# A change to a kernel

A Trainium2 kernel in raw Bass. Each change is traced through the code before it is run; then its result is given, and at the end why.

## The inputs

From the reference program:

~~~python
kernel_name = 'mk_vit_tower_d1_tok_img512_r4_b901d8'
~~~

The reference program's inputs, by name, type and shape:

~~~text
x: float32 [4, 3, 224, 224]
L0_tok_W: float32 [128, 48]
L0_tok_b: float32 [128]
L0_tok_cls: float32 [1, 1, 128]
L0_attn_Wq: float32 [128, 128]
L0_attn_bq: float32 [128]
L0_attn_Wk: float32 [128, 128]
L0_attn_bk: float32 [128]
L0_attn_Wv: float32 [128, 128]
L0_attn_bv: float32 [128]
L0_attn_Wa: float32 [1, 128]
L0_attn_ba: float32 [1]
L0_attn_Wb: float32 [1, 128]
L0_attn_bb: float32 [1]
L0_attn_cwq: float32 [128, 1, 4]
L0_attn_cbq: float32 [128]
L0_attn_cwk: float32 [128, 1, 4]
L0_attn_cbk: float32 [128]
L0_attn_cwv: float32 [128, 1, 4]
L0_attn_cbv: float32 [128]
L0_attn_norm_w: float32 [128]
L0_attn_Wg: float32 [128, 128]
L0_attn_bg: float32 [128]
L0_attn_Wo: float32 [128, 128]
L0_attn_bo: float32 [128]
L0_ffn_gfc1_w: float32 [128, 128]
L0_ffn_gfc1_b: float32 [128]
L0_ffn_gfc2_w: float32 [8, 128]
L0_ffn_gfc2_b: float32 [8]
L0_ffn_W1: float32 [512, 128]
L0_ffn_b1: float32 [512]
L0_ffn_W2: float32 [128, 512]
L0_ffn_b2: float32 [128]
L0_ffn_ln_g: float32 [128]
L0_ffn_ln_b: float32 [128]
L0_ffn_tv_W1: float32 [8, 512, 128]
L0_ffn_tv_b1: float32 [8, 512]
L0_ffn_tv_W2: float32 [8, 128, 512]
L0_ffn_tv_b2: float32 [8, 128]
L0_ffn_tv_ln_g: float32 [8, 128]
L0_ffn_tv_ln_b: float32 [8, 128]
~~~

## The kernel

This version passes the check below. Parts that the changes do not touch are left out, as marked.

~~~python
import concourse.bass as bass
from concourse import mybir
from contextlib import ExitStack
F32 = mybir.dt.float32
BF16 = mybir.dt.bfloat16
ALU = mybir.AluOpType
ACT = mybir.ActivationFunctionType
AX = mybir.AxisListType
NB = 4
IMG, PATCH = 224, 4
GRID = IMG // PATCH
TOK = GRID * GRID + 1
D = 128
C = 128
STEPS = -(-TOK // C)
LAST = TOK - C * (STEPS - 1)
PIX = 3 * PATCH * PATCH
KX = PIX + 3
TAPS = 4
HIST = TAPS - 1
LEVELS = 7
EPS = 1e-5
F = 512
FB = F // D
NE = 8
LN_MERGE = 0.03
GROUP = 4
GROUPS = STEPS // GROUP
UNITS = GROUPS + 1
def need(engine, semaphore, value):
    if not isinstance(value, int) or value > 0:
        engine.wait_ge(semaphore, value)
def apart(engine):
    engine.nop(nofuse=True)
def vit_tower(nc, x, tok_WT, tok_b, tok_cls, WqT, bq, WkT, bk, WvT, bv, WaT, ba, WbT, bb, cwqT, cbq, cwkT, cbk,
# ... lines 36 to 38 left out
    with ctx:
        def sb(name, shape, dt=F32):
            return ctx.enter_context(nc.sbuf_tensor(name, shape, dt))
        def sem(name):
            return ctx.enter_context(nc.semaphore(name))
# ... lines 44 to 55 left out
        SA = sb("SA", [D, 516])
        SB = sb("SB", [D, 512])
# ... lines 58 to 64 left out
        work = sb("work", [D, 25420])
        offset = [0]
        def tile(n, *shape):
            at = offset[0]
            offset[0] += n
            t = work[:, at:at + n]
            if len(shape) == 2:
                return t.rearrange("p (a c) -> p a c", a=shape[0])
            if len(shape) == 3:
                return t.rearrange("p (a b c) -> p a b c", a=shape[0], b=shape[1])
            return t
        xt = [tile(NB * C, NB, C) for _ in range(2)]
        XW = HIST + C
# ... lines 78 to 93 left out
        Y = [tile(NB * C, NB, C) for _ in range(2)]
        X = [tile(NB * C, NB, C) for _ in range(2)]
# ... lines 96 to 135 left out
        bank = [ctx.enter_context(nc.psum_tensor(f"bank{i}", [D, 512], F32)) for i in range(8)]
        blk_ps, X_ps, small_ps = bank[0], bank[2], bank[7]
        def by4(t):
            return t[:, :].rearrange("p (b c) -> p b c", b=NB)
        def by32(t):
            return t[:, 0:NB * 32].rearrange("p (b c) -> p b c", b=NB)
        def by64(t):
            return t[:, 0:NB * 64].rearrange("p (b c) -> p b c", b=NB)
# ... lines 144 to 260 left out
        def half(t, b, k, second):
            m = 1 << k
            if b is None:
                return t.rearrange("p b (n h m) -> p b n h m", h=2, m=m)[:, :, :, second, :]
            return t[:, b, :].rearrange("p (n h m) -> p n h m", h=2, m=m)[:, :, second, :]
        def on(j, lag):
            return not isinstance(j, int) or 0 <= j + lag < STEPS
        first, last = -2, STEPS + 1
        LOOP = (4, STEPS - 3)
        assert (LOOP[1] - LOOP[0]) % 2 == 0
        def iterations(engine, body):
            for j in range(first, LOOP[0]):
                body(j, j % 2)
            with engine.Fori(LOOP[0], LOOP[1] - 1, 2) as j:
                body(j, 0)
                body(j + 1, 1)
            for j in range(LOOP[1], last + 1):
                body(j, j % 2)
        DVE_PRO = 18
        LE, LF, LI, LC, LH = 2, 1, 0, -1, -2
        block = ctx.enter_context(nc.Block())
        def row1(v):
            return v.rearrange("(a n) -> a n", a=1)
        def col1(v):
            return v.rearrange("(p a) -> p a", a=1)
# ... lines 286 to 297 left out
        W_IN = 16 * len(weights_early)
        ffn = make_ffn(nc, ctx, sb, sem, work, locals())
        @block.sync
        def _(sp):
            sp.wait_ge(We_zero, 1)
            for dst, src in weights_early:
                sp.dma_start(dst, src).then_inc(w_in, 16)
            ffn["load"](sp)
            ffn["sync"](sp)
# ... lines 307 to 407 left out
        def _(pool):
# ... lines 409 to 457 left out
            def body(j, par):
# ... lines 459 to 465 left out
                if on(j, LE):
                    s = j + LE
                    if not isinstance(s, int) or s > 0:
                        pool.wait_ge(xs_ready, s)
                        need(pool, q_ps, s - 1)
                        need(pool, xs_shifted, s - 1)
                        apart(pool)
                        nc.gpsimd.tensor_copy(xs[par][0:KX, :, 0:HIST], xs[p][0:KX, :, C:XW]).then_inc(hist_ready, 1)
                    else:
                        nc.gpsimd.memset(xs[par][0:KX, :, 0:HIST], 0.0).then_inc(hist_ready, 1)
                if on(j, LH):
# ... lines 477 to 479 left out
                    apart(pool)
                    nc.gpsimd.tensor_scalar(var2e[:, :], mv2[:, :, 1], EPS, None, ALU.add).then_inc(var2e_ready, 1)
                    pool.wait_ge(var2e_ready, s + 1)
                    need(pool, ln2_kept, s)
                    nc.gpsimd.tensor_tensor(rstd2[:, :], var2e[:, :], half_neg[:, :], ALU.pow).then_inc(rstd2_ready, 1)
                if on(j, LE):
# ... lines 486 to 488 left out
                    apart(pool)
                    nc.gpsimd.tensor_scalar(var1e[:, :], mv1[:, :, 1], EPS, None, ALU.add).then_inc(var1e_ready, 1)
                    pool.wait_ge(var1e_ready, s + 1)
                    need(pool, rmask_done, s)
# ... lines 493 to 524 left out
                if on(j, LH):
                    s = j + LH
                    pool.wait_ge(relu_ready, s + 1)
                    need(pool, gate_summed, s)
                    n = LAST if isinstance(s, int) and s == STEPS - 1 else C
                    nc.gpsimd.tensor_tensor(gate_sum[:, :, 0:n], gate_sum[:, :, 0:n], relu_h[:, :, 0:n],
                                            ALU.add).then_inc(gate_summed, 1)
# ... lines 532 to 547 left out
        def _(dve):
            done = [0]
            def step_done(ins):
                done[0] += 1
                ins.then_inc(pro_dve, 1)
                dve.wait_ge(pro_dve, done[0])
# ... lines 554 to 559 left out
            step_done(nc.vector.tensor_reduce(wsum[0:KX, :], We[0:KX, :], AX.X, ALU.add))
            step_done(nc.vector.tensor_scalar(wmean[0:KX, :], wsum[0:KX, :], 1.0 / D, None, ALU.mult))
            step_done(nc.vector.memset(Wc, 0.0))
            step_done(nc.vector.tensor_scalar(Wc[0:KX, :], We[0:KX, :], wmean[0:KX, :], None, ALU.subtract))
            step_done(nc.vector.tensor_scalar(Wo_T[:, :], nat[:, 0, :], nw_col, None, ALU.mult))
            step_done(nc.vector.tensor_copy(gfc1_T[:, :], nat[:, 1, :]))
            step_done(nc.vector.memset(WcT, 0.0))
# ... lines 567 to 573 left out
            for dst, taps in ((SA, bank[0]), (SB, bank[1])):
                step_done(nc.vector.tensor_tensor(dst[:, 0:256], taps[:, 0:256], fold[:, 0:256], ALU.mult))
                dst_q = dst[:, 386:514] if dst is SA else dst[:, 384:512]
                step_done(nc.vector.tensor_tensor(dst_q, taps[:, 256:384], fold[:, 384:512], ALU.mult))
            step_done(nc.vector.tensor_tensor(SA[:, 0:256], bank[2][:, 0:256], SA[:, 0:256], ALU.add))
# ... lines 579 to 592 left out
            def body(j, par):
                p = 1 - par
                def new_blocks(k):
                    if not on(j, LI):
                        return
                    s = j + LI
# ... lines 599 to 602 left out
                    elif k == 5:
                        for r in (32, 96):
                            ins = nc.vector.tensor_copy(N5[r:r + 32], by32(blk_ps)[r:r + 32])
                        ins.then_inc(blk_ready, 1)
                    else:
                        m = 1 << k
                        nc.vector.tensor_tensor(half(newblk[k], None, k, 0), by64(blk_ps).rearrange("p b (n m) -> p b n m", m=m),
                                                masks[:, k, :].unsqueeze(1).broadcast_to([D, NB, 64]).rearrange("p b (n m) -> p b n m", m=m),
                                                ALU.mult).then_inc(blk_ready, 1)
                def grow(k):
                    if not on(j, LI):
                        return
                    s = j + LI
                    dve.wait_ge(Xps_done, 6 * s + k)
                    x = half(X[par], None, k, 1)
                    nc.vector.tensor_tensor(x, by64(X_ps).rearrange("p b (n m) -> p b n m", m=1 << k), x, ALU.add).then_inc(X_ready, 1)
                    dve.wait_ge(X_ready, 5 * s + k + 1)
                    nc.vector.transpose(Y[par].rearrange("p b c -> p (b c)"), X[par].rearrange("p b c -> p (b c)")).then_inc(Y_ready, 1)
# ... lines 621 to 684 left out
                if on(j, LF):
                    s = j + LF
                    dve.wait_ge(expo_ready, s + 1)
                    need(dve, ab_ready, s)
                    nc.vector.tensor_scalar(expo1[:, :], expo[:, :], 1.0, None, ALU.add).then_inc(expo1_ready, 1)
                    dve.wait_ge(expo1_ready, s + 1)
                    need(dve, g_ps, s)
# ... lines 692 to 702 left out
                if on(j, LF):
# ... lines 704 to 709 left out
                    need(dve, knorm_ready, s)
                    nc.vector.tensor_scalar(kn2[:, :], ssk[:, :], 1e-24, None, ALU.max).then_inc(kn2_ready, 1)
                    dve.wait_ge(vsum_ready, s + 1)
                    need(dve, vt_ready, s)
                    nc.vector.tensor_scalar(vmean[:, :], vsum[:, :], 1.0 / D, None, ALU.mult).then_inc(vmean_ready, 1)
                    dve.wait_ge(kn2_ready, s + 1)
                    nc.vector.reciprocal(rk2[:, :], kn2[:, :]).then_inc(rk2_ready, 1)
# ... lines 717 to 777 left out
                if on(j, LF):
# ... lines 779 to 783 left out
                    for b in range(NB):
                        ins = nc.vector.tensor_scalar(kd[p][:, b, :], kvg[p][:, b, 0:D], cdecay[:, b, C - 1:C], None, ALU.mult)
                    ins.then_inc(kd_ready, 1)
                    dve.wait_ge(knorm_ready, s + 1)
# ... lines 788 to 800 left out
        def _(pe):
# ... lines 802 to 806 left out
            pe.wait_ge(pro_dve, 8)
            mm(bank[5][:, :], WcT, rhs_all[:, 0:512], start=True, stop=False)
            mm(bank[5][:, :], onehot2, bias_row[:, 0:512], start=False, stop=True)
            mm(bank[6][:, 0:2], WcT, rhs_all[:, 512:514], start=True, stop=False)
            mm(bank[6][:, 0:2], onehot2, bias_row[:, 512:514], start=False, stop=True).then_inc(pro_pe, 1)
            mm(bank[0][:, 0:384], selA, cwT, start=True, stop=True)
            mm(bank[1][:, 0:384], selB, cwT, start=True, stop=True)
# ... lines 814 to 816 left out
            def body(j, par):
                p = 1 - par
                F_, I_, C_, H_, E_ = on(j, LF), on(j, LI), on(j, LC), on(j, LH), on(j, LE)
                s1, s0, c, h, e = j + LF, j + LI, j + LC, j + LH, j + LE
                def level_blocks(k):
                    if not I_:
                        return
                    if k <= 5:
                        pe.wait_ge(Y_ready, 5 * s0 + k)
                    else:
                        pe.wait_ge(Y5_ready, s0 + 1)
                    need(pe, blk_ready, 6 * s0 + k - 1)
                    if k >= 5:
                        apart(pe)
                    for b in range(NB):
                        if k < 5:
                            ins = mm(by64(blk_ps)[:, b], Bm[par][:, b, :], half(Y[par], b, k, 0), start=True, stop=True)
                        elif k == 5:
                            for r in (0, 64):
                                ins = mm(by32(blk_ps)[r + 32:r + 64, b], Bm[par][r:r + 32, b, r + 32:r + 64],
                                         Y[par][r:r + 32, b, r:r + 32], start=True, stop=True)
                        else:
                            ins = mm(by64(blk_ps)[64:128, b], Bm[par][0:64, b, 64:128], Y[par][0:64, b, 0:64], start=True, stop=True)
                    ins.then_inc(blk_ps_done, 1)
                def level_update(k):
                    if not I_:
                        return
                    pe.wait_ge(blk_ready, 6 * s0 + k)
# ... lines 845 to 856 left out
                    for b in range(NB):
                        if k < 5:
                            ins = mm(by64(X_ps)[:, b], newblk[k][:, b, :], half(X[par], b, k, 1), start=True, stop=True)
                        elif k == 5:
                            for r in (0, 64):
                                ins = mm(by32(X_ps)[r:r + 32, b], N5[r + 32:r + 64, b, :],
                                         X[par][r + 32:r + 64, b, r + 32:r + 64], start=True, stop=True)
                        else:
                            ins = mm(by64(X_ps)[0:64, b], N6[64:128, b, :], X[par][64:128, b, 64:128], start=True, stop=True)
                    ins.then_inc(Xps_done, 1)
                def kvg_rows(b):
                    t = bank[4 - b % 2]
                    mm(t[:, 0:386], xs[p][:, b, HIST:XW], SA[:, 0:386], start=True, stop=False)
                    mm(t[:, 0:256], xs[p][:, b, 1:1 + C], SB[:, 0:256], start=False, stop=True).then_inc(kvg_ps, 1)
                level_blocks(1)
                if C_:
# ... lines 873 to 903 left out
                if C_:
                    need(pe, h1_ready, c)
                    for b in range(NB):
                        ins = mm(by4(bank[6])[:, b, :], qT[p][:, b, :], state[:, b, :], start=True, stop=True)
                    ins.then_inc(qm_ps, 1)
                level_update(3)
                if F_:
                    pe.wait_ge(kvg_ready, NB * s1 + 2)
                    kvg_rows(3)
                if F_:
                    pe.wait_ge(kvg_ready, NB * s1 + 3)
                    mm(bank[4][:, :], SA[:, 386:514], xs[p][:, :, HIST:XW], start=True, stop=False)
                    mm(bank[4][:, :], SB[:, 384:512], xs[p][:, :, 1:1 + C], start=False, stop=True).then_inc(q_ps, 1)
                level_blocks(4)
                if C_:
                    pe.wait_ge(Zn_ready, c + 1)
                    pe.wait_ge(QMs_ready, c + 1)
                    for b in range(NB):
                        ins = mm(by4(bank[6])[:, b, :], Pm[p][:, b, :], Zn[:, b, :], start=True, stop=True)
                    ins.then_inc(pz_ps, 1)
                level_update(4)
                if C_:
                    for b in range(NB):
                        ins = mm(by4(bank[5])[:, b, :], kd[p][:, b, :], Zn[:, b, :], start=True, stop=True)
                    ins.then_inc(dm_ps, 1)
                if F_:
                    pe.wait_ge(kvg_ready, NB * s1 + 4)
                    for b in range(NB):
                        ins = tr(by4(bank[3])[:, b, :], kvg[p][:, b, 0:D], ident[:, :])
                    ins.then_inc(kT_ps, 1)
                if F_:
                    pe.wait_ge(ab_ready, s1 + 1)
                    pe.wait_ge(qT_ready, s1 + 1)
                    for b in range(NB):
                        ins = mm(by4(bank[4])[:, b, :], ab[:, b:b + 1].broadcast_to([D, D]), ident0[:, :], start=True, stop=True)
                    ins.then_inc(alpha_ps, 1)
                level_blocks(5)
                if H_:
                    pe.wait_ge(hn_ready, h + 1)
                    if C_:
                        pe.wait_ge(o_ready, c + 1)
                    for b in range(NB):
                        ins = tr(by4(bank[6])[:, b, :], hn[:, b, :], ident[:, :])
                    ins.then_inc(hnT_ps, 1)
                if F_:
                    pe.wait_ge(sqq_ready, s1 + 1)
                    need(pe, gs_ready, s1)
                    for b in range(NB):
                        ins = mm(small_ps[:, 8 + b:9 + b], sq_q[:, b, :], ones[:, 0:1], start=True, stop=True)
                    ins.then_inc(qq_ps, 1)
                level_update(5)
                if F_:
                    pe.wait_ge(kT_ready, s1 + 1)
                    pe.wait_ge(decay_ready, s1 + 1)
                    for b in range(NB):
                        ins = mm(by4(bank[4])[:, b, :], kT[p][:, b, :], kT[p][:, b, :], start=True, stop=True)
                    ins.then_inc(kk_ps, 1)
                if F_:
                    for b in range(NB):
                        ins = mm(by4(bank[3])[:, b, :], kT[p][:, b, :], qT[p][:, b, :], start=True, stop=True)
                    ins.then_inc(kq_ps, 1)
                level_blocks(6)
                if H_:
                    pe.wait_ge(hnT_ready, h + 1)
                    if C_:
                        pe.wait_ge(state_ready, c + 1)
                    mm(bank[5][:, :], gfc1_T[:, :], hnT.rearrange("p b c -> p (b c)"), start=True, stop=True).then_inc(gf_ps, 1)
                if F_:
                    pe.wait_ge(glast_ready, s1 + 1)
                    pe.wait_ge(qn2_ready, s1 + 1)
                    for b in range(NB):
                        mm(small_ps[:, 16 + b:17 + b], decay[0:1, b, :], ab[0:1, b:b + 1], start=True, stop=True)
                    mm(small_ps[:, 20:24], ones[0:1, :], glast[:, :], start=True, stop=True).then_inc(g_ps, 1)
                level_update(6)
                if E_:
                    pe.wait_ge(rmat_ready, e + 1)
                    need(pe, Y5_ready, s0 + 1)
                    for b in range(NB):
                        ins = mm(by4(bank[1])[0:KX, b, :], rmat[:, b, :], ident[:, :], start=True, stop=True)
                    ins.then_inc(rb_ps, 1)
                if C_:
                    pe.wait_ge(og_ready, c + 1)
                    pe.wait_ge(state_ready, c + 1)
                    need(pe, relu_ready, h + 1)
                    for b in range(NB):
                        ins = tr(by4(bank[5])[:, b, :], og[:, b, :], ident[:, :])
                    ins.then_inc(ogT_ps, 1)
                if C_:
                    pe.wait_ge(ogT_ready, c + 1)
                    need(pe, hnT_ready, h + 1)
                    pe.wait_ge(o_ready, c + 1)
                    for b in range(NB):
                        ins = mm(by4(bank[6])[:, b, :], ogT[:, b, :], Wo_T[:, :], start=True, stop=True)
                    ins.then_inc(wo_ps, 1)
            iterations(pe, body)
            ffn["tensor"](pe)
def make_ffn(nc, ctx, sb, sem, work, A):
    bank, h1buf, ln2, ident, ones = A["bank"], A["h1buf"], A["ln2"], A["ident"], A["ones"]
    gate_sum, by4 = A["gate_sum"], A["by4"]
    W1, b1, W2, b2, out = A["W1"], A["b1"], A["W2"], A["b2"], A["out"]
    tv_W1, tv_b1, tv_W2, tv_b2 = A["tv_W1"], A["tv_b1"], A["tv_W2"], A["tv_b2"]
    at = [0]
    def tile(*shape):
        n = 1
        for k in shape:
            n *= k
        t = work[:, at[0]:at[0] + n]
        at[0] += n
        if len(shape) == 2:
            t = t.rearrange("p (a c) -> p a c", a=shape[0])
        if len(shape) == 3:
            t = t.rearrange("p (a b c) -> p a b c", a=shape[0], b=shape[1])
        return t
    w1T = [tile(FB, D) for _ in range(2)]
    w2T = [tile(FB, D) for _ in range(2)]
    b2mix = tile(NB, D)
    ghT = [tile(GROUP, C) for _ in range(2)]
    hid = [tile(GROUP * C) for _ in range(FB)]
    fhn = [tile(GROUP, D) for _ in range(2)]
    fhnb = [tile(GROUP, D) for _ in range(2)]
    res = tile(GROUP, D)
    nrm = tile(GROUP, D)
    y = [tile(GROUP, D) for _ in range(2)]
    assert at[0] <= A["attention_end"] - 2 * NB * D
    tv1 = sb("tv1", [D, NE, FB, D])
    tv2 = sb("tv2", [D, NE, FB, D])
    w1nat = sb("w1nat", [D, FB, D])
    w2nat = sb("w2nat", [D, FB, D])
    tvb1 = sb("tvb1", [NE, F])
    tvb2 = sb("tvb2", [NE, D])
    tvln = sb("tvln", [NE, 2, D])
    ln_rows = sb("ln_rows", [1, 3, D])
    merge_w = sb("merge_w", [NE, 2, D])
    lng_lnb = sb("lng_lnb", [D, 2, D])
    lng, lnb = lng_lnb[:, 0, :], lng_lnb[:, 1, :]
    b1nat = sb("b1nat", [D, FB])
    b1mix = sb("b1mix", [D, NB, FB])
    gh = sb("gh", [D, NB])
    ghm = sb("ghm", [D, NB])
    gfc2T = sb("gfc2T", [D, NE])
    gfc2b = sb("gfc2b", [D, NE])
    gfc2b_col = sb("gfc2b_col", [NE, 1])
    g_all = sb("g_all", [D, NB, NE])
    g_T = sb("g_T", [NE, NB])
    fst = sb("fst", [D, GROUP, 6])
    fmv = sb("fmv", [D, GROUP, 2])
    fve = sb("fve", [D, GROUP])
    frs = sb("frs", [D, GROUP])
    half_neg = A["half_neg"]
    fw_in = sem("fw_in")
    merge_set = sem("merge_set")
    ln_ps = sem("ln_ps")
    ln_ready = sem("ln_ready")
    gh_sum = sem("gh_sum")
    gh_ready = sem("gh_ready")
    g_ps2 = sem("g_ps2")
    g_ready = sem("g_ready")
    bias_ps = sem("bias_ps")
    mix_step = sem("mix_step")
    b1_ready = sem("b1_ready")
    b2_ready = sem("b2_ready")
    fhn_ready = sem("fhn_ready")
    fhnb_ready = sem("fhnb_ready")
    fhT_ps = sem("fhT_ps")
    fhT_ready = sem("fhT_ready")
    hid_ps = sem("hid_ps")
    hid_ready = sem("hid_ready")
    out_ps = sem("out_ps")
    res_ready = sem("res_ready")
    fst_done = sem("fst_done")
    fmv_ready = sem("fmv_ready")
    fve_ready = sem("fve_ready")
    frs_ready = sem("frs_ready")
    nrm_ready = sem("nrm_ready")
    y1 = sem("y1")
    y2 = sem("y2")
    y_ready = sem("y_ready")
    y_out = [sem("y_out0"), sem("y_out1")]
    def row1(v):
        return v.rearrange("(a n) -> a n", a=1)
    def row(v):
        return v.partition_broadcast(D)
    loads = [
        (tvln[:, 0, :], A["tv_ln_g"][:, :]), (tvln[:, 1, :], A["tv_ln_b"][:, :]),
        (ln_rows[:, 0, :], row1(A["ln_g"])), (ln_rows[:, 1, :], row1(A["ln_b"])), (ln_rows[:, 2, :], row1(b2)),
        (gfc2T[:, :], A["gfc2_wT"][:, :]), (gfc2b[:, :], row(A["gfc2_b"])),
        (gfc2b_col[:, :], A["gfc2_b"].rearrange("(p a) -> p a", a=1)),
        (w1nat[:, :, :].rearrange("p a c -> p (a c)"), W1[:, :]), (w2nat[:, :, :], W2.rearrange("(a p) d -> p a d", p=D)),
        (b1nat[:, :], b1[:, :]), (tvb1[:, :], tv_b1[:, :]), (tvb2[:, :], tv_b2[:, :]),
    ]
    loads += [(tv1[:, e].rearrange("p a c -> p (a c)"), tv_W1[e]) for e in range(NE)]
    loads += [(tv2[:, e], tv_W2[e].rearrange("(a p) d -> p a d", p=D)) for e in range(NE)]
    LOADED = 16 * len(loads)
    def units(engine, body, image_start=None):
        for b in range(NB):
            if image_start is not None:
                image_start(b)
            u0, par = b * UNITS, b % 2
            start = 0
            if b == 0:
                body(0, 0, 0, 0, GROUP, (0, 1, GROUP))
                body(0, 1, 1, 1, GROUP, (0, 2, GROUP))
                start = 2
            with engine.Fori(start, GROUPS - 3, 2) as g:
                body(b, g, u0 + g, par, GROUP, (b, g + 1, GROUP))
                body(b, g + 1, u0 + g + 1, 1 - par, GROUP, (b, g + 2, GROUP))
            body(b, GROUPS - 2, u0 + GROUPS - 2, par, GROUP, (b, GROUPS - 1, GROUP))
            body(b, GROUPS - 1, u0 + GROUPS - 1, 1 - par, GROUP, (b, GROUPS, 1))
            body(b, GROUPS, u0 + GROUPS, par, 1, (b + 1, 0, GROUP) if b + 1 < NB else None)
    def load(sp):
        for dst, src in loads:
            sp.dma_start(dst, src).then_inc(fw_in, 16)
    def sync(sp):
        def body(b, g, u, par, n, nxt):
            sp.wait_ge(y_ready, u + 1)
            if n == GROUP:
                dst = out[b, bass.ds(g * (GROUP * C), GROUP * C), :].rearrange("(t p) d -> p t d", p=C)
                sp.dma_start(dst, y[par][:, :, :]).then_inc(y_out[par], 16)
            else:
                sp.dma_start(out[b, (STEPS - 1) * C:TOK, :], y[par][0:LAST, 0, :]).then_inc(y_out[par], 16)
        units(sp, body)
        sp.wait_ge(y_out[0], 16 * (NB * UNITS // 2))
        sp.wait_ge(y_out[1], 16 * (NB * UNITS // 2))
    def vector_early(dve):
        nc.vector.memset(merge_w[:, 0, :], LN_MERGE)
        nc.vector.memset(merge_w[0:1, 1, :], 1.0 - NE * LN_MERGE).then_inc(merge_set, 1)
    def tensor_early(pe):
        pe.wait_ge(merge_set, 1)
        pe.wait_ge(fw_in, LOADED)
        for i in range(2):
            t = bank[4][:, i * D:(i + 1) * D]
            nc.tensor.matmul(t, merge_w[:, 0, :], tvln[:, i, :], start=True, stop=False)
            ins = nc.tensor.matmul(t, merge_w[0:1, 1, :], ln_rows[:, i, :], start=False, stop=True)
        ins.then_inc(ln_ps, 1)
    def mix(dve, b, e, first):
        n = 2 * NE * b + (0 if first else 2 * e + 2)
        if first:
            if b >= 2:
                dve.wait_ge(out_ps, UNITS * (b - 1))
        else:
            dve.wait_ge(mix_step, n)
        ex = bass.ds(e, 1)
        for t, tv, nat in ((w1T[b % 2], tv1, w1nat), (w2T[b % 2], tv2, w2nat)):
            nc.vector.scalar_tensor_tensor(t.rearrange("p a c -> p (a c)"), tv[:, ex, :, :].rearrange("p e a c -> p (e a c)"),
                                           g_all[:, b, ex], (nat[:, :, :] if first else t).rearrange("p a c -> p (a c)"),
                                           ALU.mult, ALU.add).then_inc(mix_step, 1)
    def vector(dve):
        def normed(b, g, u, par, n):
            need(dve, fhT_ps, u - 1)
            need(dve, fhnb_ready, u - 1)
            for t in range(n):
                s = g * GROUP + t
                st = ln2[:, bass.ds(s, 1), b, :].rearrange("p s m -> p (s m)")
                ins = nc.vector.tensor_scalar(fhn[par][:, t, :], h1buf[:, b, bass.ds(s, 1), :].rearrange("p s c -> p (s c)"),
                                              st[:, 0:1], st[:, 1:2], ALU.subtract, ALU.mult)
            ins.then_inc(fhn_ready, 1)
        dve.wait_ge(A["gate_summed"], STEPS)
        nc.vector.tensor_reduce(gh[:, :], gate_sum, AX.X, ALU.add).then_inc(gh_sum, 1)
        dve.wait_ge(gh_sum, 1)
        nc.vector.tensor_scalar(ghm[:, :], gh[:, :], 1.0 / TOK, None, ALU.mult).then_inc(gh_ready, 1)
        dve.wait_ge(A["og_ready"], STEPS)
        dve.wait_ge(A["ln2_kept"], STEPS)
        normed(0, 0, 0, 0, GROUP)
        dve.wait_ge(g_ps2, 1)
        dve.wait_ge(fw_in, LOADED)
        nc.vector.tensor_tensor(g_all[:, :, :], bank[0][:, 0:NB * NE].rearrange("p (b e) -> p b e", b=NB),
                                gfc2b[:, :].unsqueeze(1).broadcast_to([D, NB, NE]), ALU.add)
        nc.vector.tensor_scalar(g_T[:, :], bank[0][0:NE, 64:64 + NB], gfc2b_col[:, :], None, ALU.add).then_inc(g_ready, 1)
        dve.wait_ge(g_ready, 1)
        mix(dve, 0, NE - 1, True)
        for e in range(NE - 1):
            mix(dve, 0, e, False)
        dve.wait_ge(bias_ps, 1)
        nc.vector.tensor_tensor(b1mix[:, :, :], bank[6][:, 0:NB * FB].rearrange("p (f b) -> p b f", b=NB),
                                b1nat[:, :].unsqueeze(1).broadcast_to([D, NB, FB]), ALU.add).then_inc(b1_ready, 1)
        nc.vector.tensor_copy(b2mix, by4(bank[7])).then_inc(b2_ready, 1)
        def image_start(b):
            if b + 1 < NB:
                mix(dve, b + 1, NE - 1, True)
        def body(b, g, u, par, n, nxt):
            if nxt is not None:
                normed(nxt[0], nxt[1], u + 1, 1 - par, nxt[2])
            if b + 1 < NB:
                mix(dve, b + 1, g, False)
            dve.wait_ge(out_ps, u + 1)
            dve.wait_ge(fhnb_ready, u + 1)
            nc.vector.tensor_tensor(res[:, 0:n, :], by4(bank[2])[:, 0:n, :], fhnb[par][:, 0:n, :], ALU.add).then_inc(res_ready, 1)
            dve.wait_ge(res_ready, u + 1)
            for t in range(n):
                ins = nc.vector.bn_stats(fst[:, t, :], res[:, t, :])
            ins.then_inc(fst_done, 1)
            dve.wait_ge(fst_done, u + 1)
            apart(dve)
            for t in range(n):
                ins = nc.vector.bn_aggr(fmv[:, t, :], fst[:, t, :])
            ins.then_inc(fmv_ready, 1)
            dve.wait_ge(frs_ready, u + 1)
            need(dve, y1, u)
            for t in range(n):
                ins = nc.vector.tensor_scalar(nrm[:, t, :], res[:, t, :], fmv[:, t, 0:1], frs[:, t:t + 1], ALU.subtract, ALU.mult)
            ins.then_inc(nrm_ready, 1)
        units(dve, body, image_start)
    def scalar(act):
        act.wait_ge(ln_ps, 1)
        nc.scalar.copy(lng_lnb[:, :, :], bank[4][:, 0:2 * D].rearrange("p (a c) -> p a c", a=2)).then_inc(ln_ready, 1)
        act.wait_ge(A["gate_summed"], STEPS)
        act.wait_ge(A["wo_ps"], STEPS)
        def cols_out(u, par, n):
            act.wait_ge(fhT_ps, u + 1)
            need(act, hid_ps, FB * (u - 1))
            nc.scalar.copy(ghT[par][:, 0:n, :], by4(bank[3])[:, 0:n, :]).then_inc(fhT_ready, 1)
        cols_out(0, 0, GROUP)
        act.wait_ge(b1_ready, 1)
        def body(b, g, u, par, n, nxt):
            for f in range(FB):
                act.wait_ge(hid_ps, FB * u + f + 1)
                if f == 0:
                    need(act, out_ps, u)
                nc.scalar.activation(hid[f][:, 0:n * C], bank[(0, 1, 4, 5)[f]][:, 0:n * C], ACT.Relu, bias=b1mix[:, b, f:f + 1]).then_inc(hid_ready, 1)
            if nxt is not None:
                cols_out(u + 1, 1 - par, nxt[2])
        units(act, body)
    def gpsimd(pool):
        pool.wait_ge(b2_ready, 1)
        pool.wait_ge(ln_ready, 1)
        def body(b, g, u, par, n, nxt):
            pool.wait_ge(fhn_ready, u + 1)
            need(pool, res_ready, u - 1)
            nc.gpsimd.tensor_tensor(fhnb[par][:, 0:n, :], fhn[par][:, 0:n, :], b2mix[:, b, :].unsqueeze(1).broadcast_to([D, n, D]), ALU.add).then_inc(fhnb_ready, 1)
            pool.wait_ge(fmv_ready, u + 1)
            apart(pool)
            nc.gpsimd.tensor_scalar(fve[:, 0:n], fmv[:, 0:n, 1], EPS, None, ALU.add).then_inc(fve_ready, 1)
            pool.wait_ge(fve_ready, u + 1)
            need(pool, nrm_ready, u)
            nc.gpsimd.tensor_tensor(frs[:, 0:n], fve[:, 0:n], half_neg[:, 0:n], ALU.pow).then_inc(frs_ready, 1)
            pool.wait_ge(nrm_ready, u + 1)
            need(pool, y_out[par], (u - par) * 8)
            nc.gpsimd.tensor_tensor(y[par][:, 0:n, :], nrm[:, 0:n, :], lng.unsqueeze(1).broadcast_to([D, n, D]), ALU.mult).then_inc(y1, 1)
            pool.wait_ge(y1, u + 1)
            nc.gpsimd.tensor_tensor(y[par][:, 0:n, :], y[par][:, 0:n, :], lnb.unsqueeze(1).broadcast_to([D, n, D]), ALU.add).then_inc(y2, 1)
            pool.wait_ge(y2, u + 1)
            apart(pool)
            nc.gpsimd.tensor_tensor(y[par][:, 0:n, :], y[par][:, 0:n, :], h1buf[:, b, bass.ds(g * GROUP, n), :], ALU.add).then_inc(y_ready, 1)
        units(pool, body)
    def tensor(pe):
        mm, tr = nc.tensor.matmul, nc.tensor.transpose
        def to_cols(u, par, n):
            pe.wait_ge(fhn_ready, u + 1)
            need(pe, fhT_ready, u)
            for t in range(n):
                ins = tr(by4(bank[3])[:, t, :], fhn[par][:, t, :], ident[:, :])
            ins.then_inc(fhT_ps, 1)
        tensor_early(pe)
        pe.wait_ge(gh_ready, 1)
        for b in range(NB):
            mm(bank[0][:, b * NE:(b + 1) * NE], ghm[:, b:b + 1].broadcast_to([D, D]), gfc2T[:, :], start=True, stop=True)
        mm(bank[0][0:NE, 64:64 + NB], gfc2T[:, :], ghm[:, :], start=True, stop=True).then_inc(g_ps2, 1)
        to_cols(0, 0, GROUP)
        pe.wait_ge(g_ready, 1)
        for f in range(FB):
            mm(bank[6][:, f * NB:(f + 1) * NB], tvb1[:, f * D:(f + 1) * D], g_T[:, :], start=True, stop=True)
        for b in range(NB):
            mm(by4(bank[7])[:, b, :], g_T[:, b:b + 1].broadcast_to([NE, D]), tvb2[:, :], start=True, stop=False)
            ins = mm(by4(bank[7])[:, b, :], ones[0:1, :], ln_rows[:, 2, :], start=False, stop=True)
        ins.then_inc(bias_ps, 1)
        pe.wait_ge(ln_ready, 1)
        def body(b, g, u, par, n, nxt):
            pe.wait_ge(fhT_ready, u + 1)
            w1, w2 = w1T[b % 2], w2T[b % 2]
            def hidden(f):
                need(pe, hid_ready, FB * (u - 1) + f + 1)
                mm(bank[(0, 1, 4, 5)[f]][:, 0:n * C], w1[:, f, :], ghT[par][:, 0:n, :].rearrange("p t c -> p (t c)"), start=True, stop=True).then_inc(hid_ps, 1)
            def project(f):
                pe.wait_ge(hid_ready, FB * u + f + 1)
                if f == 0:
                    need(pe, res_ready, u)
                for t in range(n):
                    ins = mm(by4(bank[2])[:, t, :], hid[f][:, t * C:(t + 1) * C], w2[:, f, :], start=(f == 0 and t == 0),
                             stop=(f == FB - 1), skip_group_check=True)
                if f == FB - 1:
                    ins.then_inc(out_ps, 1)
            for f in range(FB):
                hidden(f)
            project(0)
            project(1)
            if nxt is not None:
                to_cols(u + 1, 1 - par, nxt[2])
            project(2)
            project(3)
        units(pe, body, lambda b: pe.wait_ge(mix_step, 2 * NE * (b + 1)))
    return {"sync": sync, "vector": vector, "scalar": scalar, "gpsimd": gpsimd, "tensor": tensor,
            "load": load, "vector_early": vector_early}
_INS = ['x'] + ['L0_tok_' + n for n in ('W', 'b', 'cls')] + ['L0_attn_' + n for n in (
    'Wq', 'bq', 'Wk', 'bk', 'Wv', 'bv', 'Wa', 'ba', 'Wb', 'bb', 'cwq', 'cbq', 'cwk', 'cbk', 'cwv', 'cbv', 'norm_w',
    'Wg', 'bg', 'Wo', 'bo')] + ['L0_ffn_' + n for n in (
        'gfc1_w', 'gfc1_b', 'gfc2_w', 'gfc2_b', 'W1', 'b1', 'W2', 'b2', 'ln_g', 'ln_b', 'tv_W1', 'tv_b1', 'tv_W2',
        'tv_b2', 'tv_ln_g', 'tv_ln_b')]
_TRANSPOSED = ['L0_tok_W'] + ['L0_attn_' + n for n in ('Wq', 'Wk', 'Wv', 'Wa', 'Wb', 'Wg', 'Wo')] + [
    'L0_ffn_gfc1_w', 'L0_ffn_gfc2_w', 'L0_ffn_W1', 'L0_ffn_W2']
def kernel(**inputs):
    import numpy as _np
    import concourse.bacc as _bacc
    from concourse import mybir as _mybir
    from concourse.bass_utils import run_bass_kernel_spmd as _run
    nc = _bacc.Bacc("TRN2", target_bir_lowering=False, num_devices=1)
    arrays, args = {}, []
    for name in _INS:
        a = _np.asarray(inputs[name])
        if name == 'x':
            a = a.reshape(NB, 3, GRID, PATCH, GRID, PATCH).transpose(1, 3, 5, 0, 2, 4).reshape(PIX, NB, GRID * GRID)
        elif name in _TRANSPOSED:
            a = a.T
        elif name in ('L0_ffn_tv_W1', 'L0_ffn_tv_W2'):
            a = a.transpose(0, 2, 1)
        elif name.startswith('L0_attn_cw'):
            a = a.reshape(D, TAPS).T
        elif name == 'L0_ffn_b1':
            a = a.reshape(FB, D).T
        a = _np.ascontiguousarray(a)
        arrays[f"in_{name}_dram"] = a
        args.append(nc.dram_tensor(f"in_{name}_dram", a.shape, _mybir.dt.from_np(a.dtype), kind="ExternalInput").ap())
    args.append(nc.dram_tensor("out_0_dram", (NB, TOK, D), _mybir.dt.float32, kind="ExternalOutput").ap())
    vit_tower(nc, *args)
    r = _run(nc, [arrays], core_ids=[0])
    return r.results[0]["out_0_dram"]
~~~

## The check

Each version is built for the chip and then run in the instruction-level simulator with its race detector on. The run must end, and the outputs must be finite and agree with the reference within bounds. A version can fail by a data race, a semaphore race, a deadlock, NaN or inf, wrong values, a read of memory that it has not written, or a refusal by the build. The simulator fills memory that was never written with NaN and refuses most reads of bytes that still belong to an earlier tile.

## Change 1, to the kernel above

~~~diff
--- before.py
+++ after.py
@@ -1101,20 +1101,21 @@
             u0, par = b * UNITS, b % 2
             start = 0
             if b == 0:
-                body(0, 0, 0, 0, GROUP, (0, 1, GROUP))
-                body(0, 1, 1, 1, GROUP, (0, 2, GROUP))
+                body(0, 0, 0, 0, GROUP, (0, 1, GROUP), (0, 2, GROUP))
+                body(0, 1, 1, 1, GROUP, (0, 2, GROUP), (0, 3, GROUP))
                 start = 2
             with engine.Fori(start, GROUPS - 3, 2) as g:
-                body(b, g, u0 + g, par, GROUP, (b, g + 1, GROUP))
-                body(b, g + 1, u0 + g + 1, 1 - par, GROUP, (b, g + 2, GROUP))
-            body(b, GROUPS - 2, u0 + GROUPS - 2, par, GROUP, (b, GROUPS - 1, GROUP))
-            body(b, GROUPS - 1, u0 + GROUPS - 1, 1 - par, GROUP, (b, GROUPS, 1))
-            body(b, GROUPS, u0 + GROUPS, par, 1, (b + 1, 0, GROUP) if b + 1 < NB else None)
+                body(b, g, u0 + g, par, GROUP, (b, g + 1, GROUP), (b, g + 2, GROUP))
+                body(b, g + 1, u0 + g + 1, 1 - par, GROUP, (b, g + 2, GROUP), (b, g + 3, GROUP))
+            later = ((b + 1, 0, GROUP), (b + 1, 1, GROUP)) if b + 1 < NB else (None, None)
+            body(b, GROUPS - 2, u0 + GROUPS - 2, par, GROUP, (b, GROUPS - 1, GROUP), (b, GROUPS, 1))
+            body(b, GROUPS - 1, u0 + GROUPS - 1, 1 - par, GROUP, (b, GROUPS, 1), later[0])
+            body(b, GROUPS, u0 + GROUPS, par, 1, later[0], later[1])
     def load(sp):
         for dst, src in loads:
             sp.dma_start(dst, src).then_inc(fw_in, 16)
     def sync(sp):
-        def body(b, g, u, par, n, nxt):
+        def body(b, g, u, par, n, nxt, nxt2):
             sp.wait_ge(y_ready, u + 1)
             if n == GROUP:
                 dst = out[b, bass.ds(g * (GROUP * C), GROUP * C), :].rearrange("(t p) d -> p t d", p=C)
@@ -1164,6 +1165,7 @@
         dve.wait_ge(A["og_ready"], STEPS)
         dve.wait_ge(A["ln2_kept"], STEPS)
         normed(0, 0, 0, 0, GROUP)
+        normed(0, 1, 1, 1, GROUP)
         dve.wait_ge(g_ps2, 1)
         dve.wait_ge(fw_in, LOADED)
         nc.vector.tensor_tensor(g_all[:, :, :], bank[0][:, 0:NB * NE].rearrange("p (b e) -> p b e", b=NB),
@@ -1180,13 +1182,10 @@
         def image_start(b):
             if b + 1 < NB:
                 mix(dve, b + 1, NE - 1, True)
-        def body(b, g, u, par, n, nxt):
-            if nxt is not None:
-                normed(nxt[0], nxt[1], u + 1, 1 - par, nxt[2])
-            if b + 1 < NB:
-                mix(dve, b + 1, g, False)
+        def body(b, g, u, par, n, nxt, nxt2):
             dve.wait_ge(out_ps, u + 1)
             dve.wait_ge(fhnb_ready, u + 1)
+            need(dve, nrm_ready, u)
             nc.vector.tensor_tensor(res[:, 0:n, :], by4(bank[2])[:, 0:n, :], fhnb[par][:, 0:n, :], ALU.add).then_inc(res_ready, 1)
             dve.wait_ge(res_ready, u + 1)
             for t in range(n):
@@ -1197,11 +1196,15 @@
             for t in range(n):
                 ins = nc.vector.bn_aggr(fmv[:, t, :], fst[:, t, :])
             ins.then_inc(fmv_ready, 1)
+            if nxt2 is not None:
+                normed(nxt2[0], nxt2[1], u + 2, par, nxt2[2])
             dve.wait_ge(frs_ready, u + 1)
             need(dve, y1, u)
             for t in range(n):
                 ins = nc.vector.tensor_scalar(nrm[:, t, :], res[:, t, :], fmv[:, t, 0:1], frs[:, t:t + 1], ALU.subtract, ALU.mult)
             ins.then_inc(nrm_ready, 1)
+            if b + 1 < NB:
+                mix(dve, b + 1, g, False)
         units(dve, body, image_start)
     def scalar(act):
         act.wait_ge(ln_ps, 1)
@@ -1214,7 +1217,7 @@
             nc.scalar.copy(ghT[par][:, 0:n, :], by4(bank[3])[:, 0:n, :]).then_inc(fhT_ready, 1)
         cols_out(0, 0, GROUP)
         act.wait_ge(b1_ready, 1)
-        def body(b, g, u, par, n, nxt):
+        def body(b, g, u, par, n, nxt, nxt2):
             for f in range(FB):
                 act.wait_ge(hid_ps, FB * u + f + 1)
                 if f == 0:
@@ -1224,18 +1227,22 @@
                 cols_out(u + 1, 1 - par, nxt[2])
         units(act, body)
     def gpsimd(pool):
-        pool.wait_ge(b2_ready, 1)
-        pool.wait_ge(ln_ready, 1)
-        def body(b, g, u, par, n, nxt):
+        def biased(b, u, par, n):
             pool.wait_ge(fhn_ready, u + 1)
             need(pool, res_ready, u - 1)
             nc.gpsimd.tensor_tensor(fhnb[par][:, 0:n, :], fhn[par][:, 0:n, :], b2mix[:, b, :].unsqueeze(1).broadcast_to([D, n, D]), ALU.add).then_inc(fhnb_ready, 1)
+        pool.wait_ge(b2_ready, 1)
+        pool.wait_ge(ln_ready, 1)
+        biased(0, 0, 0, GROUP)
+        def body(b, g, u, par, n, nxt, nxt2):
             pool.wait_ge(fmv_ready, u + 1)
             apart(pool)
             nc.gpsimd.tensor_scalar(fve[:, 0:n], fmv[:, 0:n, 1], EPS, None, ALU.add).then_inc(fve_ready, 1)
             pool.wait_ge(fve_ready, u + 1)
             need(pool, nrm_ready, u)
             nc.gpsimd.tensor_tensor(frs[:, 0:n], fve[:, 0:n], half_neg[:, 0:n], ALU.pow).then_inc(frs_ready, 1)
+            if nxt is not None:
+                biased(nxt[0], u + 1, 1 - par, nxt[2])
             pool.wait_ge(nrm_ready, u + 1)
             need(pool, y_out[par], (u - par) * 8)
             nc.gpsimd.tensor_tensor(y[par][:, 0:n, :], nrm[:, 0:n, :], lng.unsqueeze(1).broadcast_to([D, n, D]), ALU.mult).then_inc(y1, 1)
@@ -1267,7 +1274,7 @@
             ins = mm(by4(bank[7])[:, b, :], ones[0:1, :], ln_rows[:, 2, :], start=False, stop=True)
         ins.then_inc(bias_ps, 1)
         pe.wait_ge(ln_ready, 1)
-        def body(b, g, u, par, n, nxt):
+        def body(b, g, u, par, n, nxt, nxt2):
             pe.wait_ge(fhT_ready, u + 1)
             w1, w2 = w1T[b % 2], w2T[b % 2]
             def hidden(f):
~~~

### Trace

1. The hunks, in order.
 - `units`: each `body` gets a seventh argument `nxt2`, the unit two ahead. `later` is new.
 - `sync`: signature only.
 - `vector` prologue: `normed(0, 1, 1, 1, GROUP)` is added and writes `fhn[1]`, incrementing `fhn_ready`.
 - `vector` body, top: `normed(u + 1)` and `mix` are removed, and `need(dve, nrm_ready, u)` is added before the `res` write.
 - `vector` body, lower: `normed(..., u + 2, par, ...)` goes after `fmv_ready`; `mix` goes after `nrm_ready`.
 - `scalar`, `tensor`: signature only.
 - `gpsimd`: the `fhnb` add becomes `biased`, called for unit 0 in the prologue and for u + 1 after `frs_ready`.

2. Constants. TOK = 3137, STEPS = 25, GROUPS = 6, UNITS = 7. `Fori(start, 3, 2)` gives g = 0, 2 for b > 0 and g = 2 for b = 0, followed by static g = 4, 5, 6. Every `body` definition (sync, vector, scalar, gpsimd, tensor) takes seven arguments and every call passes seven.

3. Does `nxt2` name the right unit?
 - b = 0: g=0 gives 2 and g=1 gives 3. Loop g=2 gives 4, and its second half gives g+3 = 5.
 - g=4 gives (b, 6, 1). g=5 gives (b+1, 0). g=6 gives (b+1, 1).
 - Together with the prologue's 0 and 1, each unit is normalised exactly once, in order.
 - For b = 3, `later` is `(None, None)`, so g=5 and g=6 normalise nothing. Unit 27 (g=6) was normalised in unit 25's body. Total `fhn_ready` is 28.
 - Index bound: the largest loop value is g = 2, so s reaches 5*4+3 = 23, below 25. The exclusive end of 3 keeps the loop value at 2 at most.

4. Buffer parity of `normed(u + 2, par)`. It writes `fhn[par]`, last used by unit u. Its waits become `fhT_ps >= u + 1` and `fhnb_ready >= u + 1`. The readers of unit u's `fhn` are the transposes of `to_cols(u)`, whose last one makes `fhT_ps` u+1, and `biased(u)`, which makes `fhnb_ready` u+1. Both readers are covered. In the prologue, unit 1 asks for 0 and writes the untouched `fhn[1]`.

5. `fhn[1]` lies in `work`, over attention tiles, and is now written before `g_ps2`. By the tile order it spans columns 6144 to 6655. Could an attention read still be in flight?
 - Which attention tiles sit there is in left-out lines.
 - The write follows `dve.wait_ge(A["gate_summed"], STEPS)`, `og_ready` 25 and `ln2_kept` 25.
 - `gate_summed` 25 comes from Pool after `relu_ready` 25. The printed `gf_ps` matmul sits in the H stage at j = 26, behind `hn_ready` 25 and `hnT_ready` 25.
 - In PE's stream, that matmul follows every C-stage matmul of step 24 (j = 25), including the `dm_ps` and `wo_ps` ones. The Trainium skill, in its TensorE page, states that matmuls complete in program order.
 - The H matmul at j = 26 is the last attention matmul. `relu_ready` has to come after its output for the gate sum to be right, and that producer is left out.
 - `fhn[0]` sits beside it and is written under the same waits. The attention readers visible in print are finished by then.

6. The PE side of `fhn`. `to_cols(u + 1)` in PE body u waits `fhn_ready >= u + 2`. That value comes from Vector body u-1, which needs only `out_ps >= u`, from PE body u-1. For u = 0 it is the prologue's second `normed`. No cycle arises. Can a later increment meet the wait wrongly? All increments come from Vector's one in-order stream, and the increment to u+3 (body u) is emitted after its wait on `out_ps >= u + 1`, which PE raises after `to_cols(u + 1)`. At the start the count may be 2 when PE asks for 1, and both writes are then complete.

7. `biased(u + 1)` on Pool.
 - It waits `fhn_ready >= u + 2`, which Vector gives in body u-1 (prologue for unit 1), and `res_ready >= u`.
 - It writes `fhnb[1 - par]`, last read by Vector's `res` add of unit u-1, which makes `res_ready` u. That is covered.
 - Vector body u+1 waits `fhnb_ready >= u + 2`, given after Pool's `frs_ready` u+1, which needs `fmv_ready` u+1 from Vector body u. That is acyclic.
 - Unit 0: `biased(0, 0, 0, GROUP)` follows the `b2_ready` wait, so `b2mix` is written. For unit 7, `nxt[0]` = 1 selects image 1's row. At g=5 the call uses n = 1, matching unit 6. The last body has `nxt` None. The count ends at 28.

8. `res`, `fst`, `fmv`, `nrm`, `frs` with the top `normed` and `mix` gone. The removed waits were `fhT_ps` u, `fhnb_ready` u and `mix_step`.
 - `res` write of u against the `nrm` read of u-1: closed by `need(dve, nrm_ready, u)`.
 - `fmv` write of u against the `nrm` read of u-1: the same wait. Against Pool's read of u-1: `frs_ready >= u` was waited before `nrm` u-1.
 - `fst` write against `bn_aggr` u-1: that `frs_ready` wait follows Pool's `fmv_ready` wait.
 - `nrm` write: `need(dve, y1, u)`. Pool's y1 of u-1 needs `nrm_ready` u, already given, and the interposed `biased(u)` needs `fhn_ready` u+1 and `res_ready` u-1, both earlier. No hang.
 - `nrm` reads `fmv` after `frs_ready` u+1, which follows Pool's wait on `fmv_ready` u+1, so the same-engine read is fenced.
 - `frs` write on Pool keeps `need(pool, nrm_ready, u)`.

9. `mix` moved to the end.
 - For image b+1, `image_start(b)` does e = 7, giving 16(b+1)+2. Then g = 0..6 waits 16(b+1)+2g+2 and adds two each time, reaching 16(b+2).
 - PE's image b+1 waits for 16(b+2). Vector reaches it at the end of body (b, 6), whose waits (`out_ps` of image b, `frs_ready`, `y1`) need nothing from PE's image b+1. The `normed` for (b+1, 1) there asks for `fhT_ps` u+1 only. No deadlock.
 - The next `image_start` now follows at once. Its `mix(b + 2, 7, True)` writes `w1T[b % 2]` and waits `out_ps >= 7(b+1)`, so image b's matmuls are finished. It does not touch `w1T[(b+1) % 2]`. PE's `mix_step` wait can be passed by later increments, but they come in Vector's order, after the data it needs.

10. PSUM. Bank 2: PE's `project(0)` waits `res_ready >= u`, and Vector's add waits `out_ps >= u + 1`. Bank 3: `to_cols(u + 1)` waits `fhT_ready >= u + 1`. `normed` touches only SBUF, and Pool gets no PSUM operand. For `y`, the wait on `y_out[par]` of `(u - par) * 8` is unchanged, and `(u - par)` remains the even base.

11. Weighing. No certain fault was found. The arithmetic per element is unchanged, so the values should hold. The riskiest new access is the early write of `fhn[1]` over attention space; `dve.wait_ge(A["gate_summed"], STEPS)` closes it as far as the printed code shows. Next is the two-ahead overwrite of `fhn[par]`, closed by `need(dve, fhT_ps, u - 1)` and `need(dve, fhnb_ready, u - 1)` evaluated at u+2. The forecast is a pass.

Verdict before the run: it passes the check (chance of passing: 89 in 100).

### Result

The version passed the check.

## Why change 1 passed

A near version failed with a data race:

~~~text
RaceCondition: Single-core race (core 0)
WRITE(work) without proper synchronization with prior op READ(work) which is DVE instruction #2006, but this WRITE is only synchronized with DVE instructions through #2005.
Prior Instruction I-4117 : DVE TensorScalarPtr wait:S[frs_ready]>=1 out=[dt.float32@work_set+8192:[[25420, 128], [1, 128]]] in=[dt.float32@work_set+7680:[[25420, 128], [1, 128]], dt.float32@fmv_set:[[8, 128], [1, 1]], dt.float32@frs_set:[[4, 128], [1, 1]]] op0=AluOpType.subtract reverse0=False op1=AluOpType.mult reverse1=False apply_transpose=False is_tensor_scalar_addr=False is_scalar_tensor_tensor=False is_tensor_tensor_scan=False negate_second_output=False 
[cut]
~~~

From that version to this one:

~~~diff
--- before.py
+++ after.py
@@ -1186,4 +1186,5 @@
             dve.wait_ge(out_ps, u + 1)
             dve.wait_ge(fhnb_ready, u + 1)
+            need(dve, nrm_ready, u)
             nc.vector.tensor_tensor(res[:, 0:n, :], by4(bank[2])[:, 0:n, :], fhnb[par][:, 0:n, :], ALU.add).then_inc(res_ready, 1)
             dve.wait_ge(res_ready, u + 1)
~~~

The tightest spot is the rewrite of `res` by unit u, while unit u-1's `nrm` instructions may still be reading it on the same Vector queue.

In the passing kernel the `res` add was covered indirectly. It waited for `fhnb_ready` u+1, and Pool issued that add only after its own `pool.wait_ge(nrm_ready, u + 1)` of body u-1, which is `nrm_ready` u. The change hoists the Pool add into `biased(nxt[0], u + 1, ...)`, ahead of that wait, so `fhnb_ready` no longer implies that the `nrm` reads are done. The kernel before the change had a second cover wherever a next unit existed. `out_ps` u+1 follows `to_cols(u + 1)`, which waits for `fhn_ready` u+2, and Vector gave that count in `normed(u + 1)`, after the `nrm` instructions of u-1. The change moves that `normed` ahead of those `nrm` instructions, so this cover goes too. Within an image the moved `mix` does not help either, since its `mix_step` wait covers Vector's instructions only through earlier `mix` instructions, which come before the `nrm` instructions of u-1. The added `need(dve, nrm_ready, u)` restores the order directly.

The near version lacks only that line. Its message names the reader, I-4117: output at `work` offset 8192 (`nrm`), input at 7680 (`res`), waiting `frs_ready` 1, so unit 0, t = 0. The writer is cut from the message; likely it is unit 1's `res` add. The message itself gives the rule for two DVE instructions like these: an overwrite must be synchronized with the prior read, even on the same engine. Whether the near version would corrupt data on a chip was not run.

The trace in hindsight. The forecast was right. Step 8 decided it: "`res` write of u against the `nrm` read of u-1: closed by `need(dve, nrm_ready, u)`". It did not say that the old cover ran through Pool's `fhnb_ready`, and step 11 ranked the `fhn[1]` write as riskiest instead.

Step 6 is false in "which needs only `out_ps >= u`": Vector body u-1 also waits for `fhnb_ready` u and `nrm_ready` u-1, and its `normed` for `fhT_ps` u. The absence of a cycle stands. Step 9 is false in "asks for `fhT_ps` u+1 only": it also needs `fhnb_ready` u+1, already met.

Step 5 rested on left-out lines for the attention tiles and the `relu_ready` producer; the pass settles that doubt for the simulator.

To carry over. When a producer on another engine is hoisted past one of its waits, list what its semaphore used to imply for the consumers. Here `fhnb_ready` had implied `nrm_ready`, and a buffer rewritten by its own reading engine then needed its own wait.
